# A change to a kernel

A Trainium2 kernel in raw Bass. Each change is traced through the code before it is run; then its result is given, and at the end why.

## The inputs

From the reference program:

~~~python
kernel_name = 'mk_macaron_d1_jaxref_r4_6227c6'
_drawn_inputs = setup_inputs
def setup_inputs(seed: int=0):
    np.random.seed(seed)
    _w = jnp.asarray
    def _L0_attn_setup():
        import jax, jax.numpy as jnp
        import numpy as np
        LAMBDA_0 = 1.0
        EPS = 1e-06
        key = jax.random.key(seed)
        ks = jax.random.split(key, 5)
        B, T, D, H = (4, 512, 256, 128)
        x = jax.random.normal(ks[0], (B, T, D), dtype=jnp.float32)
        Wq = jax.random.normal(ks[1], (H, D), dtype=jnp.float32) * D ** (-0.5)
        Wk = jax.random.normal(ks[2], (H, D), dtype=jnp.float32) * D ** (-0.5)
        Wv = jax.random.normal(ks[3], (H, D), dtype=jnp.float32) * D ** (-0.5)
        Wo = jax.random.normal(ks[4], (D, H), dtype=jnp.float32) * H ** (-0.5)
        bq = jnp.zeros((H,), jnp.float32)
        bk = jnp.zeros((H,), jnp.float32)
        bv = jnp.zeros((H,), jnp.float32)
        bo = jnp.zeros((D,), jnp.float32)
        return {'x': x, 'Wq': Wq, 'bq': bq, 'Wk': Wk, 'bk': bk, 'Wv': Wv, 'bv': bv, 'Wo': Wo, 'bo': bo}
    _L0_attn_in = _L0_attn_setup()
    def _L0_ffn_setup():
        import jax, jax.numpy as jnp
        import numpy as np
        EMB = 256
        FF = 4 * EMB
        def _ternary(w):
            scale = jnp.maximum(jnp.mean(jnp.abs(w)), 1e-08)
            w_t = jnp.clip(jnp.round(w / scale), -1.0, 1.0)
            return w + jax.lax.stop_gradient(w_t - w)
        key = jax.random.key(seed)
        kx, k1, k2, kb1, kb2 = jax.random.split(key, 5)
        x = jax.random.normal(kx, (4, 512, EMB), dtype=jnp.float32)
        lim1 = 1.0 / np.sqrt(EMB)
        lim2 = 1.0 / np.sqrt(FF)
        W1 = jax.random.uniform(k1, (FF, EMB), jnp.float32, -lim1, lim1)
        b1 = jax.random.uniform(kb1, (FF,), jnp.float32, -lim1, lim1)
        W2 = jax.random.uniform(k2, (EMB, FF), jnp.float32, -lim2, lim2)
        b2 = jax.random.uniform(kb2, (EMB,), jnp.float32, -lim2, lim2)
        return {'x': x, 'W1': W1, 'b1': b1, 'W2': W2, 'b2': b2}
    _L0_ffn_in = _L0_ffn_setup()
    _d = {'L0_attn_x': _L0_attn_in['x'], 'L0_attn_Wq': _L0_attn_in['Wq'], 'L0_attn_bq': _L0_attn_in['bq'], 'L0_attn_Wk': _L0_attn_in['Wk'], 'L0_attn_bk': _L0_attn_in['bk'], 'L0_attn_Wv': _L0_attn_in['Wv'], 'L0_attn_bv': _L0_attn_in['bv'], 'L0_attn_Wo': _L0_attn_in['Wo'], 'L0_attn_bo': _L0_attn_in['bo'], 'L0_ffn_W1': _L0_ffn_in['W1'], 'L0_ffn_b1': _L0_ffn_in['b1'], 'L0_ffn_W2': _L0_ffn_in['W2'], 'L0_ffn_b2': _L0_ffn_in['b2']}
    _x0 = _d['L0_attn_x']
    _d['L0_attn_x'] = jax.random.normal(jax.random.fold_in(jax.random.key(seed), 1), (8, 1024, 256), dtype=_x0.dtype)
    del _x0
    return _d
def setup_inputs(seed=0):
    import zlib
    import numpy as np
    out = dict(_drawn_inputs(seed))
    spreads = {'L0_attn_bq': (0.0, 0.1),
     'L0_attn_bk': (0.0, 0.1),
     'L0_attn_bv': (0.0, 0.1),
     'L0_attn_bo': (0.0, 2.0)}
    factors = {'L0_ffn_b1': 8.0, 'L0_ffn_b2': 200.0}
    for name, (base, spread) in spreads.items():
        noise = np.random.default_rng([zlib.crc32(name.encode()), seed]).standard_normal(out[name].shape)
        drawn = base * np.exp(spread * noise) if base else spread * noise
        out[name] = jnp.asarray(drawn.astype(out[name].dtype))
    for name, factor in factors.items():
        out[name] = (out[name] * factor).astype(out[name].dtype)
    return out
~~~

## The kernel

This version passes the check below. Parts that the changes do not touch are left out, as marked.

~~~python
from contextlib import ExitStack
import concourse.bass as bass
from concourse import mybir
F32 = mybir.dt.float32
F16 = mybir.dt.float16
ALU = mybir.AluOpType
ACT = mybir.ActivationFunctionType
AX_X = mybir.AxisListType.X
P = 128
BATCH, T, D = 8, 1024, 256
H = 128
FF = 1024
# ... lines 13 to 18 left out
CHUNKS = T // P
NP = BATCH * CHUNKS
GROUP = 4
NG = NP // GROUP
LN_EPS = 1e-5
NORM_EPS = 1e-6
W = 32
RW = W // 2
NW = P // W
# ... lines 28 to 30 left out
class Step:
    def __init__(self, pair, parity):
        self.pair, self.s, self.n = pair, parity, pair * 2 + parity
    def later(self, k):
        p = self.s + k
        return Step(self.pair + p // 2, p % 2)
# ... lines 37 to 44 left out
def is_first(st):
    return isinstance(st.n, int) and st.n == 0
def is_last(st, count):
    return isinstance(st.n, int) and st.n == count - 1
def prepare(nc, ctx, a, c):
    def sb(name, shape, dt=F32):
        return ctx.enter_context(nc.sbuf_tensor(name, shape, dt))
# ... lines 52 to 55 left out
    c.ident = sb("ident", [P, P])
    c.ident16 = sb("ident16", [P, P], F16)
    c.causal = sb("causal", [P, P])
# ... lines 59 to 64 stand in the diff
        def sem(name):
            return own.enter_context(nc.semaphore(name))
        raw = [tmp("w1_raw", [P, DC * FF]), tmp("w2_raw", [P, FC * D])]
# ... lines 68 to 76 left out
        ps = own.enter_context(nc.psum_tensor("mean_psum", [P, 2], F32))
# ... lines 78 to 85 left out
        with nc.Block() as block:
            @block.sync
            def _(sp):
                sp.dma_start(raw[0][:].rearrange("p (c f) -> p c f", c=DC),
                             a["W1T"].rearrange("(c p) f -> p c f", p=P)).then_inc(w_in[0], 16)
                sp.dma_start(raw[1][:].rearrange("p (c d) -> p c d", c=FC),
                             a["W2T"].rearrange("(c p) d -> p c d", p=P)).then_inc(w_in[1], 16)
                sp.dma_start(c.b1[:], a["b1"]).then_inc(small_in, 16)
                sp.dma_start(b2_rows[:], a["b2"].partition_broadcast(P)).then_inc(small_in, 16)
                sp.wait_ge(small_in, 32)
            @block.scalar
            def _(act):
                for i in range(2):
                    act.wait_ge(w_in[i], 16)
                    nc.scalar.activation(absw[:, i], raw[i][:], ACT.Abs).then_inc(abs_done, 1)
                act.wait_ge(small_in, 32)
                nc.scalar.mul(c.hb2[:], b2_rows[:], 0.5)
            @block.gpsimd
            def _(pool_):
                nc.gpsimd.memset(mean_w[:], 1.0 / (FF * D)).then_inc(consts, 1)
                nc.gpsimd.memset(c.ident[:], 0.0).then_inc(pool, 1)
                nc.gpsimd.memset(c.causal[:], 1.0).then_inc(pool, 1)
                nc.gpsimd.memset(c.minus_half[:], -0.5)
                nc.gpsimd.memset(c.eps[:], LN_EPS)
                nc.gpsimd.memset(c.plus_half[:], 0.5)
                pool_.wait_ge(pool, 2)
                nc.gpsimd.affine_select(out=c.ident[:], in_=c.ident[:], compare_op=ALU.not_equal, fill=1.0,
                                        base=0, pattern=[[1, P]], channel_multiplier=-1).then_inc(pool, 1)
                nc.gpsimd.affine_select(out=c.causal[:], in_=c.causal[:], compare_op=ALU.is_ge, fill=0.0,
# ... lines 115 to 120 stand in the diff
                def link(ins):
                    n[0] += 1
                    ins.then_inc(dve, 1)
                    v.wait_ge(dve, n[0])
                for i in range(2):
                    v.wait_ge(abs_done, i + 1)
                    link(nc.vector.tensor_reduce(part[:, i], absw[:, i].rearrange("p (a b) -> p a b", b=64),
                                                 AX_X, ALU.add))
                    nc.vector.tensor_reduce(colsum[:, i:i + 1], part[:, i], AX_X, ALU.add).then_inc(sums_done, 1)
                v.wait_ge(mean_done, 1)
                link(nc.vector.tensor_scalar(thr[:, 0], ps[:], 1e-8, 0.5, ALU.max, ALU.mult))
                link(nc.vector.tensor_scalar(thr[:, 1], thr[:, 0], -1.0, None, ALU.mult))
                for i in range(2):
                    nc.vector.tensor_scalar(above[:, i], raw[i][:], thr[:, 0, i:i + 1], None, ALU.is_gt)
                    link(nc.vector.tensor_scalar(below[:, i], raw[i][:], thr[:, 1, i:i + 1], None, ALU.is_lt))
                for i in range(2):
                    nc.vector.tensor_tensor(tern[i], above[:, i], below[:, i], ALU.subtract)
            @block.tensor
            def _(pe):
                pe.wait_ge(consts, 1)
                pe.wait_ge(sums_done, 2)
                nc.tensor.matmul(ps[:], mean_w[:], colsum[:], start=True, stop=True).then_inc(mean_done, 1)
def feed_forward(nc, name, src, dst, c):
    x_v = src.rearrange("(n p t) d -> n p t d", p=P, t=BT)
    o_v = dst.rearrange("(n p t) d -> n p t d", p=P, t=BT)
    with ExitStack() as ctx:
        def sb(what, shape, dt=F32):
            return ctx.enter_context(nc.sbuf_tensor(f"{name}_{what}", shape, dt))
        def psum(what, shape, dt=F32):
            return ctx.enter_context(nc.psum_tensor(f"{name}_{what}", shape, dt))
        def sem(what):
            return ctx.enter_context(nc.semaphore(f"{name}_{what}"))
# ... lines 153 to 191 left out
        with nc.Block() as block:
            @block.sync
            def _(sp):
                def load(st):
                    if not (isinstance(st.n, int) and st.n < 2):
                        wait(sp, xn_done, st.n - 1)
                        wait(sp, xb_done, st.n - 1)
                    sp.dma_start(x[st.s][:], x_v[st.n]).then_inc(x_in[st.s], 16)
                def step(st):
                    if two_ahead(st):
                        load(st.later(2))
                load(Step(0, 0))
                load(Step(0, 1))
                run(sp, step)
            @block.vector
            def _(v):
                def stats(st):
                    v.wait_ge(x_in[st.s], 16 * (st.pair + 1))
                    for t in range(BT):
                        i = nc.vector.bn_stats(bn[:, t], x[st.s][:, t])
                    i.then_inc(bn_done, 1)
                    v.wait_ge(bn_done, st.n + 1)
                    wait(v, rstd_done, st.n)
                    nc.vector.memset(gate[:], 0.0)
                    for t in range(BT):
                        i = nc.vector.bn_aggr(mv[:, t], bn[:, t])
                    i.then_inc(stats_done, 1)
# ... lines 219 to 226 left out
                def rest(st, f):
                    v.wait_ge(g_done, FC * st.n + f + 1)
                    if f == 0:
                        wait(v, y_done, BT * (st.n - 1)) if not is_first(st) else None
                    nc.vector.tensor_tensor(hl[st.s][:, f], ps_h[f % 4][:], hh[st.s][:, f],
                                            ALU.subtract).then_inc(hl_done, 1)
                def copy_xT(st):
                    v.wait_ge(tr_done, st.n + 1)
                    wait(v, h_done, FC * (st.n - 1)) if not is_first(st) else None
# ... lines 236 to 245 left out
                def step(st):
                    first, last, prev = is_first(st), is_last(st, NBLOCK), st.later(-1)
                    if not last:
                        normalise(st.later(1))
                    for f in range(FC):
# ... lines 251 to 255 left out
                        if f == 6 and two_ahead(st):
                            stats(st.later(2))
                    if not first:
                        finish(prev, BT - 1)
                stats(Step(0, 0))
                normalise(Step(0, 0))
                stats(Step(0, 1))
# ... lines 263 to 266 left out
            @block.gpsimd
            def _(pool):
# ... lines 269 to 278 left out
                def add_bias(st):
                    pool.wait_ge(x_in[st.s], 16 * (st.pair + 1))
                    wait(pool, xo_done, BT * (st.n - 1)) if not is_first(st) else None
# ... lines 282 to 294 left out
            @block.scalar
            def _(act):
                def high(st):
                    act.wait_ge(xn_done, st.n + 1)
                    wait(act, tr_done, st.n)
                    nc.scalar.activation(xh[:], xn[:], ACT.Copy).then_inc(xh_done, 1)
                def gelu(st, f):
                    act.wait_ge(h_done, FC * st.n + f + 1)
                    if f == 0:
                        wait(act, y_done, BT * (st.n - 1)) if not is_first(st) else None
# ... lines 305 to 324 left out
            @block.tensor
            def _(pe):
                def turn(st):
                    pe.wait_ge(xh_done, st.n + 1)
                    pe.wait_ge(xl_done, st.n + 1)
                    wait(pe, xT_done, 2 * st.n)
                    for i, part in enumerate((xh, xl)):
                        for d in range(DC):
                            for t in range(BT):
                                ins = nc.tensor.transpose(ps_t[i][:, d, t * P:(t + 1) * P],
                                                          part[:, t, d * P:(d + 1) * P], c.ident16[:])
                    ins.then_inc(tr_done, 1)
                def first_product(st, f):
                    if f == 0:
                        pe.wait_ge(xT_done, 2 * (st.n + 1))
                    if not (is_first(st) and f < 4):
# ... lines 341 to 348 left out
                def second_product(st, t, half):
                    if t == 0 and half == 0:
                        pe.wait_ge(hl_done, FC * (st.n + 1))
                    if half == 0 and not (is_first(st) and t < 2):
                        pe.wait_ge(xo_done, BT * st.n + t - 1)
                    for f in range(half * FC // 2, (half + 1) * FC // 2):
# ... lines 355 to 357 left out
                    if half:
                        ins.then_inc(y_done, 1)
                def step(st):
                    first, last, prev = is_first(st), is_last(st, NBLOCK), st.later(-1)
                    for f in range(FC):
# ... lines 363 to 365 left out
                        if f == 5 and not last:
                            turn(st.later(1))
                    if not first:
                        second_product(prev, BT - 1, 1)
                turn(Step(0, 0))
                run(pe, step)
                for t in range(BT):
                    for half in range(2):
                        second_product(Step((NBLOCK - 1) // 2, (NBLOCK - 1) % 2), t, half)
def project(nc, x1, m, c, a):
# ... lines 376 to 379 left out
    with ExitStack() as ctx:
        def sb(what, shape, dt=F32):
            return ctx.enter_context(nc.sbuf_tensor(f"proj_{what}", shape, dt))
        def psum(what, shape, dt=F32):
            return ctx.enter_context(nc.psum_tensor(f"proj_{what}", shape, dt))
        def sem(what):
            return ctx.enter_context(nc.semaphore(f"proj_{what}"))
# ... lines 387 to 408 left out
        ps_a = psum("ps_a", [P, HC, DC, P])
        ps_q = [psum(f"ps_q{i}", [P, 512]) for i in range(2)]
        ps_x = [psum(f"ps_x{i}", [P, HC, P]) for i in range(2)]
# ... lines 412 to 418 stand in the diff
        ve_done = sem("ve_done")
        rstd_done = sem("rstd_done")
        xn_done = sem("xn_done")
# ... lines 422 to 444 left out
        with nc.Block() as block:
            @block.sync
            def _(sp):
                def load(st):
                    if not (isinstance(st.n, int) and st.n < 2):
                        wait(sp, xn_done, st.n - 1)
                    sp.dma_start(x[st.s][:], x_v[st.n]).then_inc(x_in[st.s], 16)
                def store(st):
                    lo, hi = HC * st.s, HC * st.s + HC
                    sp.wait_ge(vs_done, st.n + 1)
                    sp.dma_start(vs_v[st.pair, :, lo:hi], vs[st.s][:]).then_inc(stored[st.s], 16)
                    sp.wait_ge(qT_done, st.n + 1)
                    sp.dma_start(qT_v[st.pair, :, lo:hi], qT[st.s][:]).then_inc(stored[st.s], 16)
                    sp.wait_ge(uT_done, st.n + 1)
                    sp.dma_start(uT_v[st.pair, :, lo:hi], uT[st.s][:]).then_inc(stored[st.s], 16)
# ... lines 460 to 468 stand in the diff
            @block.vector
            def _(v):
                def stats(st):
                    v.wait_ge(x_in[st.s], 16 * (st.pair + 1))
                    for t in range(HC):
                        i = nc.vector.bn_stats(bn[:, t], x[st.s][:, t])
                    i.then_inc(bn_done, 1)
                    v.wait_ge(bn_done, st.n + 1)
                    wait(v, rstd_done, st.n)
                    nc.vector.memset(gate[:], 0.0)
                    for t in range(HC):
                        i = nc.vector.bn_aggr(mv[:, t], bn[:, t])
                    i.then_inc(stats_done, 1)
# ... lines 482 to 488 left out
                def add_bias(st, j):
                    if j == 0 and not is_first(st):
# ... lines 491 to 508 left out
                    nc.vector.tensor_scalar(norm_eps[:], norm[:], NORM_EPS, None, ALU.add).then_inc(norm_eps_done, 1)
                    v.wait_ge(norm_eps_done, st.n + 1)
                    nc.vector.reciprocal(rnorm[:], norm_eps[:]).then_inc(rnorm_done, 1)
# ... lines 512 to 517 stand in the diff
                        return
                    wait(v, kk_done, HC * st.n + j)
                    nc.vector.tensor_tensor(m.KK[:, bass.ds(st.pair + (chunk + 1) * BATCH, 1), :],
                                            ps_p[:, j:j + 1], m.KK[:, bass.ds(st.pair + chunk * BATCH, 1), :],
                                            ALU.add).then_inc(kk_done, 1)
                def step(st):
# ... lines 524 to 535 left out
                    stage(st, 1, stats)
                    bias_(2)
                    sums(2)
                    dot(0)
                    dot(1)
                    sums(3)
# ... lines 542 to 553 stand in the diff
                def rsqrt(st):
                    pool.wait_ge(stats_done, st.n + 1)
                    nc.gpsimd.tensor_tensor(ve[:], mv[:, :, 1], c.eps[:], ALU.add).then_inc(ve_done, 1)
# ... lines 557 to 568 left out
                                            ALU.mult).then_inc(vs_done, 1)
                def step(st):
                    stage(st, 1, rsqrt)
# ... lines 572 to 588 stand in the diff
                def copy_aT(st):
                    act.wait_ge(ta_done, st.n + 1)
                    if not is_first(st):
                        wait(act, q_done, HC * (st.n - 1))
                    for i in range(2):
                        nc.scalar.activation(aT[st.s][:, 2 * i:2 * i + 2], ps_a[:, 2 * i:2 * i + 2],
                                             ACT.Copy).then_inc(aT_done, 1)
# ... lines 596 to 603 left out
                def scale_u(st):
                    act.wait_ge(rnorm_done, st.n + 1)
                    if not is_first(st):
                        wait(act, p_done, st.n - 1)
                    for j in range(HC):
                        i = nc.scalar.activation(u[st.s][:, j], qkv[st.s][:, j, H:2 * H], ACT.Copy,
                                                 scale=rnorm[:, j:j + 1])
                    i.then_inc(u_done, 1)
                def copy_qu(st):
                    act.wait_ge(tx_done, st.n + 1)
                    wait(act, stored[st.s], 48 * st.pair)
                    nc.scalar.activation(qT[st.s][:], ps_x[0][:], ACT.Copy).then_inc(qT_done, 1)
                    nc.scalar.activation(uT[st.s][:], ps_x[1][:], ACT.Copy).then_inc(uT_done, 1)
# ... lines 617 to 627 left out
            @block.tensor
            def _(pe):
# ... lines 630 to 636 left out
                def product(st, j):
                    if j == 0:
                        pe.wait_ge(aT_done, 2 * (st.n + 1))
                    if not (is_first(st) and j < 2):
# ... lines 641 to 670 left out
LEAF_IN, LEAF_OUT, TURN_N, SCHUR, FIRST, ROWS, COLUMNS = (
    "leaf in", "leaf out", "turn n", "schur", "first", "rows", "columns")
PLAN = [(LEAF_IN, 0, 32), (LEAF_OUT, 0, 32), (SCHUR, 0, 32),
        (LEAF_IN, 32, 32), (TURN_N, 0, 32), (FIRST, 0, 32), (LEAF_OUT, 32, 32), (COLUMNS, 0, 32), (SCHUR, 0, 64),
        (LEAF_IN, 64, 32), (TURN_N, 32, 32), (ROWS, 0, 32), (FIRST, 0, 64), (LEAF_OUT, 64, 32), (SCHUR, 64, 32),
        (LEAF_IN, 96, 32), (TURN_N, 64, 32), (FIRST, 64, 32), (LEAF_OUT, 96, 32), (COLUMNS, 64, 32)]
END = {"rows": [(TURN_N, 96, 32), (ROWS, 64, 32), (ROWS, 0, 64)], "columns": [(COLUMNS, 0, 64)]}
BANKS = 6
def groups_of(w):
    n = 512 // w
    return n, NP // n
def bank_users(kind, w):
    count = groups_of(w)[1]
    if kind == LEAF_OUT:
        return ["act"] * 4 + ["dve"]
    if kind == SCHUR:
        return ["act"] + ["act", "dve"] * (count - 1) + ["dve"]
    return ["act"] * {LEAF_IN: 1, TURN_N: 4}.get(kind, count)
class Fills:
    def __init__(self, plan):
        self.start, self.users = [], []
        for kind, _, w in plan:
            self.start.append(len(self.users))
            self.users += bank_users(kind, w)
    def emptied(self, n, engine):
        return self.users[:n].count(engine)
def y_fill(g):
# ... lines 698 to 704 stand in the diff
        def sb(what, shape, dt=F32):
            return ctx.enter_context(nc.sbuf_tensor(f"{name}_{what}", shape, dt))
        def psum(what, shape, dt=F32):
            return ctx.enter_context(nc.psum_tensor(f"{name}_{what}", shape, dt))
        def sem(what):
            return ctx.enter_context(nc.semaphore(f"{name}_{what}"))
        KK, Tn, Tt, dinv, ndinv = m.KK, m.Tn, m.Tt, m.dinv, m.ndinv
        prod = sb("rank_one", [P, RW, W])
        mult = [sb(f"multipliers{i}", [P, W]) for i in range(2)]
        dl = sb("lane_dinv", [P, W])
        Y = [sb(f"Y{i}", [P, 512]) for i in range(2)]
        YV = {w: sb(f"Yd_and_V{w}", [P, NP, w]) for w in (32, 64)}
        ps_lane = psum("ps_lane", [P, 2, 512])
        M = ps_lane[:].rearrange("p a (b x) -> p (a b) x", x=2 * W)
        ps = [psum(f"ps{i}", [P, 512]) for i in range(BANKS)]
        lane_reset = sem("lane_reset")
        leaf_in = sem("leaf_in")
        row_done = sem("lane_row")
        chain = sem("lane_chain")
        leaf_done = sem("leaf_done")
        filled = sem("bank_filled")
# ... lines 726 to 731 stand in the diff
            return o // W
# ... lines 733 to 738 stand in the diff
                def note(ins):
                    links[0] += 1
                    ins.then_inc(chain, 1)
# ... lines 742 to 748 stand in the diff
                            shape = [NP, W - 1 - j]
                            i = nc.vector.scalar_tensor_tensor(
                                out=mult[j % 2][lanes, j + 1 - h:W - h], in0=R[lanes, j, j + 1:W], scalar=-1.0,
# ... lines 752 to 755 left out
                    for h in range(2):
                        i = nc.vector.tensor_copy(R[h * NP:(h + 1) * NP, 0, :W + 1], M[0:NP, 0, :W + 1])
                    i.then_inc(row_done, 1)
                    v.wait_ge(row_done, W * r + 1)
                    inverse = note(nc.vector.reciprocal(dl[:, 0:1], R[:, 0, 0:1]))
                    v.wait_ge(chain, inverse)
                    scaled = multipliers(0)
                    for j in range(W - 1):
                        v.wait_ge(chain, scaled)
                        own = ((j + 1) % 2) * NP
                        window = slice(j + 1, W + j + 2)
                        for h in range(2):
                            lanes = slice(h * NP, (h + 1) * NP)
                            i = nc.vector.scalar_tensor_tensor(
                                out=R[lanes, j + 1, window], in0=R[lanes, j, window],
                                scalar=mult[j % 2][lanes, j + 1 - h:j + 2 - h],
                                in1=M[own:own + NP, (j + 1) // 2, window], op0=ALU.mult, op1=ALU.add)
                        i.then_inc(row_done, 1)
                        r0 = (j + 2) // 2
                        n = RW - r0
                        window = slice(j + 1, W + j + 1)
                        shape = [P, n, W]
                        if n:
                            v.wait_ge(chain, links[0])
                            i = nc.vector.tensor_tensor(prod[:, :n],
                                                        mult[j % 2][:, 2 * r0::2].unsqueeze(2).to_broadcast(shape),
                                                        R[:, j:j + 1, window].to_broadcast(shape), ALU.mult)
                            product = note(i)
                        v.wait_ge(row_done, W * r + j + 2)
                        i = nc.vector.reciprocal(dl[:, j + 1:j + 2], R[:, j + 1, j + 1:j + 2])
                        if j == W - 2:
# ... lines 787 to 789 left out
                        if n:
                            v.wait_ge(chain, product)
                            note(nc.vector.tensor_tensor(M[:, r0:r0 + 1, window], M[:, r0:r0 + 1, window],
# ... lines 793 to 795 left out
                        if n > 1:
                            note(nc.vector.tensor_tensor(M[:, r0 + 1:, window], M[:, r0 + 1:, window],
                                                         prod[:, 1:n], ALU.add))
                def leaf_out(index, o):
                    n = fills.start[index] + 4
                    v.wait_ge(filled, n + 1)
                    nc.vector.tensor_copy(dinv[span(o, W)], ps[n % BANKS][0:W, 0:NP])
                    nc.vector.tensor_scalar(ndinv[span(o, W)], ps[n % BANKS][0:W, 0:NP], -1.0, None,
                                            ALU.mult).then_inc(dve_emptied, 1)
                def schur(index, o, w):
                    n, count = groups_of(w)
                    b1, b2 = span(o, w), span(o + w, w)
                    def scale(g):
                        pr = slice(g * n, g * n + n)
# ... lines 810 to 813 left out
                    def update(g):
                        pr = slice(g * n, g * n + n)
                        fill = fills.start[index] + s_fill(g, count)
                        v.wait_ge(filled, fill + 1)
                        nc.vector.tensor_tensor(KK[b2, pr, b2],
                                                ps[fill % BANKS][b2].rearrange("i (p j) -> i p j", p=n),
# ... lines 820 to 826 left out
                for index, (kind, o, w) in enumerate(plan):
                    if kind == LEAF_IN:
                        leaf(index, o)
                    elif kind == LEAF_OUT:
                        leaf_out(index, o)
                    elif kind == SCHUR:
                        schur(index, o, w)
            @block.scalar
            def _(act):
                def empty(fill, dst, src):
# ... lines 837 to 843 stand in the diff
                    for q in range(4):
                        fill, at = first + q, o + 8 * q
                        empty(fill, Tt[span(o, W), :, at:at + 8],
                              ps[fill % BANKS][0:W].rearrange("j (i p) -> j p i", i=8))
                    if leaf_number(o) + 1 < NW:
                        act.wait_ge(leaf_done, leaf_number(o) + 1)
                        reset_lanes()
                def turn_n(first, o):
                    for q in range(4):
                        fill, at = first + q, o + 8 * q
                        empty(fill, Tn[span(o, W), :, at:at + 8],
                              ps[fill % BANKS][0:W].rearrange("i (j p) -> i p j", j=8))
                def schur(first, o, w):
                    for g in range(groups_of(w)[1]):
                        fill = first + y_fill(g)
                        empty(fill, Y[g % 2][span(o, w)], ps[fill % BANKS][span(o, w)])
                def block_out(first, w, at, dst):
                    n, count = groups_of(w)
                    for g in range(count):
                        fill = first + g
                        empty(fill, dst(slice(g * n, g * n + n)),
                              ps[fill % BANKS][at].rearrange("i (p j) -> i p j", p=n))
                reset_lanes()
                for index, (kind, o, w) in enumerate(plan):
                    first, b1, b2 = fills.start[index], span(o, w), span(o + w, w)
                    if kind == LEAF_IN:
                        leaf_in_(first)
                    elif kind == LEAF_OUT:
                        leaf_out(first, o)
                    elif kind == TURN_N:
                        turn_n(first, o)
                    elif kind == SCHUR:
                        schur(first, o, w)
                    elif kind == FIRST:
                        block_out(first, w, b2, lambda pr: YV[w][b2, pr])
                    elif kind == ROWS:
                        block_out(first, w, b2, lambda pr: Tn[b2, pr, b1])
                    else:
                        block_out(first, w, b1, lambda pr: Tt[b1, pr, b2])
            @block.tensor
            def _(pe):
                def free(fill):
                    last = fill - BANKS
# ... lines 887 to 890 left out
                    return ps[fill % BANKS]
# ... lines 892 to 894 left out
                def leaf_in_(first, o):
                    b = span(o, W)
                    pe.wait_ge(lane_reset, leaf_number(o) + 1)
                    to = free(first)
                    for j in range(RW):
                        i = nc.tensor.transpose(to[0:NP, j * W:(j + 1) * W], KK[b, :, o + 2 * j + 1], c.ident[b, b])
                    i.then_inc(filled, 1)
                    for j in range(RW):
                        i = nc.tensor.transpose(M[0:NP, j, 0:W], KK[b, :, o + 2 * j], c.ident[b, b])
                    i.then_inc(leaf_in, 1)
                def turn(fill, source):
                    to = free(fill)
                    for k in range(8):
                        i = nc.tensor.transpose(to[0:W, k * NP:(k + 1) * NP], source(k), c.ident[0:NP, 0:NP])
                    i.then_inc(filled, 1)
                def leaf_out(first, o):
# ... lines 911 to 923 stand in the diff
                    def reduce_right(g):
                        fill = first + y_fill(g)
                        to = free(fill)
                        for k in range(n):
                            p = g * n + k
                            i = nc.tensor.matmul(to[b1, k * w:(k + 1) * w], Tt[b1, p, b1], KK[b1, p, b2],
# ... lines 930 to 933 left out
                    for g in range(count):
# ... lines 935 to 938 left out
                        fill = first + s_fill(g, count)
                        to = free(fill)
# ... lines 941 to 944 left out
                def products(first, w, at, left, right):
                    n, count = groups_of(w)
                    all_emptied(first)
                    for g in range(count):
                        to = free(first + g)
                        for k in range(n):
                            p = g * n + k
                            i = nc.tensor.matmul(to[at, k * w:(k + 1) * w], left(p), right(p), start=True, stop=True)
# ... lines 953 to 958 stand in the diff
                    elif kind == LEAF_OUT:
                        leaf_out(first, o)
                    elif kind == TURN_N:
                        turn_n(first, o)
                    elif kind == SCHUR:
                        schur(index, first, o, w)
                    elif kind == FIRST:
                        products(first, w, b2, lambda p: YV[w][b1, p], lambda p: Tn[b1, p, b1])
                    elif kind == ROWS:
                        products(first, w, b2, lambda p: Tt[b2, p, b2], lambda p: YV[w][b2, p])
                    else:
                        products(first, w, b1, lambda p: YV[w][b2, p], lambda p: Tt[b2, p, b2])
def gram(nc, m, c):
    uT_v, UA_v = (y.rearrange("(g k) i j -> g i k j", k=GROUP) for y in (m.uT, m.UA))
    with ExitStack() as ctx:
        def sb(what, shape, dt=F32):
            return ctx.enter_context(nc.sbuf_tensor(f"gram_{what}", shape, dt))
        def psum(what):
            return [ctx.enter_context(nc.psum_tensor(f"gram_{what}{i}", [P, GROUP, P], F32)) for i in range(2)]
        def sem(what):
            return ctx.enter_context(nc.semaphore(f"gram_{what}"))
        group = [P, GROUP, P]
        uTa, uTb, Td, A, WW, UA = ([sb(f"{x}{s}", group) for s in range(2)]
                                   for x in ("uT_for_w", "uT_for_g", "Td", "A", "W", "UA"))
# ... lines 983 to 989 left out
        with nc.Block() as block:
            @block.sync
            def _(sp):
# ... lines 993 to 1003 left out
                def step(st):
# ... lines 1005 to 1007 left out
                    if not is_first(st):
# ... lines 1009 to 1015 left out
            @block.vector
            def _(v):
                def scale(st):
                    if not is_first(st):
                        wait(v, a_done, st.n - 1)
                    nc.vector.tensor_tensor(Td[st.s][:], m.Tn[:, bass.ds(st.n * GROUP, GROUP), :],
                                            m.dinv[:, bass.ds(st.n * GROUP, GROUP)].unsqueeze(2).to_broadcast(group),
                                            ALU.mult).then_inc(td_done, 1)
                def copy_w(st):
                    v.wait_ge(w_done, st.n + 1)
                    if not is_first(st):
# ... lines 1027 to 1034 left out
                def step(st):
# ... lines 1036 to 1038 left out
                    if not is_first(st):
# ... lines 1040 to 1043 left out
            @block.scalar
            def _(act):
                def copy_a(st):
                    act.wait_ge(a_done, st.n + 1)
                    if not is_first(st):
                        wait(act, w_done, st.n - 1)
                    nc.scalar.activation(A[st.s][:], ps_a[st.s][:], ACT.Copy).then_inc(A_done, 1)
                def copy_ua(st):
                    act.wait_ge(u_done, st.n + 1)
                    wait(act, stored[st.s], 16 * st.pair)
                    nc.scalar.activation(UA[st.s][:], ps_u[st.s][:], ACT.Copy).then_inc(UA_done, 1)
                def step(st):
                    if not is_last(st, NG):
                        copy_a(st.later(1))
                    if not is_first(st):
                        copy_ua(st.later(-1))
                copy_a(Step(0, 0))
                steps(act, NG, step)
                copy_ua(Step(NG // 2 - 1, 1))
            @block.tensor
            def _(pe):
                def inverse(st):
                    pe.wait_ge(td_done, st.n + 1)
                    if not is_first(st):
                        wait(pe, A_done, st.n - 1)
                    for k in range(GROUP):
                        i = nc.tensor.matmul(ps_a[st.s][:, k], Td[st.s][:, k], m.Tn[:, bass.ds(st.n * GROUP + k, 1), :],
                                             start=True, stop=True)
                    i.then_inc(a_done, 1)
                def times_u(st):
                    pe.wait_ge(ua_in[st.s], 16 * (st.pair + 1))
                    pe.wait_ge(A_done, st.n + 1)
                    if not is_first(st):
# ... lines 1077 to 1080 left out
                def products(st):
                    pe.wait_ge(ub_in[st.s], 16 * (st.pair + 1))
                    pe.wait_ge(W_done, st.n + 1)
                    if not is_first(st):
# ... lines 1085 to 1092 left out
                def step(st):
# ... lines 1094 to 1096 left out
                    if not is_first(st):
# ... lines 1098 to 1101 left out
def outputs(nc, x1, x2, m, c, a):
    x_v, o_v = (y.rearrange("(b c t) d -> c t b d", b=BATCH, t=P) for y in (x1, x2))
    UA_v, qT_v, vs_v = (y.rearrange("(g k) i j -> g i k j", k=GROUP) for y in (m.UA, m.qT, m.vs))
    with ExitStack() as ctx:
        def sb(what, shape, dt=F32):
            return ctx.enter_context(nc.sbuf_tensor(f"out_{what}", shape, dt))
        def psum(what, shape):
            return ctx.enter_context(nc.psum_tensor(f"out_{what}", shape, F32))
        def sem(what):
            return ctx.enter_context(nc.semaphore(f"out_{what}"))
        group = [P, GROUP, P]
        wide = [P, GROUP, D]
        UA, qT, v0, vd, zT, zn, sc, oT, M = ([sb(f"{x}{s}", group) for s in range(2)]
                                             for x in ("UA", "qT", "v", "v_over_d", "zT", "z", "scores", "oT", "M"))
# ... lines 1116 to 1129 left out
        with nc.Block() as block:
            @block.sync
            def _(sp):
                def load(st, tiles, src, landed, used):
                    if not (isinstance(st.n, int) and st.n < 2):
                        wait(sp, used, st.n - 1)
                    sp.dma_start(tiles[st.s][:], src).then_inc(landed[st.s], 16)
                def load_ua(st):
                    load(st, UA, UA_v[st.n], UA_in, z_done)
                def load_rest(st):
                    load(st, v0, vs_v[st.n], v_in, vd_done)
                    load(st, qT, qT_v[st.n], q_in, o_done)
                    load(st, x, x_v[st.pair, :, GROUP * st.s:GROUP * st.s + GROUP], x_in, xb_done)
                def step(st):
                    if not is_last(st, NG):
                        load_ua(st.later(1))
                        load_rest(st.later(1))
                sp.dma_start(wo[:], a["WoT"]).then_inc(w_in, 16)
                sp.dma_start(bo[:], a["bo"].partition_broadcast(P)).then_inc(w_in, 16)
                load_ua(Step(0, 0))
                load_rest(Step(0, 0))
                steps(sp, NG, step)
            @block.gpsimd
            def _(pool):
                def scale_v(st):
                    pool.wait_ge(v_in[st.s], 16 * (st.pair + 1))
                    pool.wait_ge(dcol_done, st.n + 1)
                    if not is_first(st):
                        wait(pool, m_done, st.n - 1)
                    nc.gpsimd.tensor_tensor(vd[st.s][:], v0[st.s][:], dcol[st.s][:].unsqueeze(2).to_broadcast(group),
                                            ALU.mult).then_inc(vd_done, 1)
                def add_bias(st):
                    pool.wait_ge(x_in[st.s], 16 * (st.pair + 1))
                    if not is_first(st):
                        wait(pool, xo_done, st.n - 1)
                    nc.gpsimd.tensor_tensor(xb[st.s][:], x[st.s][:], bo[:].unsqueeze(1).to_broadcast(wide),
                                            ALU.add).then_inc(xb_done, 1)
                def step(st):
                    if not is_last(st, NG):
                        scale_v(st.later(1))
                    add_bias(st)
                pool.wait_ge(w_in, 32)
                scale_v(Step(0, 0))
                steps(pool, NG, step)
            @block.vector
            def _(v):
                def pick_d(st):
                    if not is_first(st):
# ... lines 1178 to 1180 left out
                def mask(st):
                    v.wait_ge(s_done, st.n + 1)
                    if not is_first(st):
# ... lines 1184 to 1186 left out
                def update(st):
                    v.wait_ge(m_done, st.n + 1)
                    nc.vector.tensor_tensor(M[st.s][:], ps_m[:], M[st.s][:], ALU.add).then_inc(M_done, 1)
# ... lines 1190 to 1194 left out
                def step(st):
# ... lines 1196 to 1198 left out
                    if not is_first(st):
                        residual(st.later(-1))
                    update(st)
                for s in range(2):
                    nc.vector.memset(M[s][:], 0.0).then_inc(M_zero, 1)
# ... lines 1204 to 1207 left out
            @block.scalar
            def _(act):
                def copy(st, dst, src, made, used, done):
                    act.wait_ge(made, st.n + 1)
                    if not is_first(st):
                        wait(act, used, st.n - 1)
                    nc.scalar.activation(dst[st.s][:], src[:], ACT.Copy).then_inc(done, 1)
                def store(st):
                    act.wait_ge(xo_done, st.n + 1)
                    act.dma_start(o_v[st.pair, :, GROUP * st.s:GROUP * st.s + GROUP], xo[st.s][:]
                                  ).then_inc(stored[st.s], 16)
                def step(st):
                    if not is_last(st, NG):
                        copy(st.later(1), zT, ps_z, z_done, n_done, zT_done)
                    copy(st, zn, ps_n, n_done, m_done, zn_done)
                    if not is_first(st):
                        store(st.later(-1))
                    copy(st, oT, ps_o, o_done, r_done, oT_done)
                copy(Step(0, 0), zT, ps_z, z_done, n_done, zT_done)
                steps(act, NG, step)
                store(Step(NG // 2 - 1, 1))
                for s in range(2):
                    act.wait_ge(stored[s], 16 * NG // 2)
            @block.tensor
            def _(pe):
                def z_product(st):
                    pe.wait_ge(UA_in[st.s], 16 * (st.pair + 1))
                    wait(pe, zT_done, st.n)
                    for k in range(GROUP):
                        i = nc.tensor.matmul(ps_z[:, k], UA[st.s][:, k], m.Tt[:, bass.ds(st.n * GROUP + k, 1), :],
# ... lines 1238 to 1250 left out
                def attend(st):
# ... lines 1252 to 1254 left out
                    if is_first(st):
# ... lines 1256 to 1258 left out
                    for k in range(GROUP):
                        nc.tensor.matmul(ps_o[:, k], vd[st.s][:, k], sc[st.s][:, k], start=True, stop=False)
                        i = nc.tensor.matmul(ps_o[:, k], M[st.s][:, k], qT[st.s][:, k], start=False, stop=True)
# ... lines 1262 to 1273 left out
                def step(st):
# ... lines 1275 to 1277 left out
                    if not is_first(st):
# ... lines 1279 to 1286 left out
def macaron(nc, a, out):
    def dram(name, shape):
        return nc.dram_tensor(name, shape, F32, kind="Internal").ap()
    x1, x2 = dram("x1_scratch", (TOKENS, D)), dram("x2_scratch", (TOKENS, D))
    m = Names()
    m.qT, m.uT, m.vs, m.UA = (dram(f"{n}_scratch", (NP, P, P)) for n in ("qT", "uT", "vs", "UA"))
    with ExitStack() as ctx:
        c = Names()
        prepare(nc, ctx, a, c)
        feed_forward(nc, "ffn1", a["x"], x1, c)
# ... lines 1297 to 1308 stand in the diff
    import numpy as np
    import concourse.bacc as bacc
    from concourse import mybir as _mybir
# ... lines 1312 to 1326 left out
    for k, v in laid.items():
        arrays[f"in_{k}"] = np.ascontiguousarray(v)
        aps[k] = nc.dram_tensor(f"in_{k}", v.shape, _mybir.dt.from_np(v.dtype), kind="ExternalInput").ap()
    out = nc.dram_tensor("out_x", (TOKENS, D), F32, kind="ExternalOutput").ap()
# ... lines 1331 to 1333 left out
~~~

## The check

Each version is built for the chip and then run in the instruction-level simulator with its race detector on. The run must end, and the outputs must be finite and agree with the reference within bounds. A version can fail by a data race, a semaphore race, a deadlock, NaN or inf, wrong values, a read of memory that it has not written, or a refusal by the build. The simulator fills memory that was never written with NaN and refuses most reads of bytes that still belong to an earlier tile.

## Change 1, to the kernel above

~~~diff
--- before.py
+++ after.py
@@ -59,6 +59,8 @@
     c.minus_half = sb("minus_half", [P, BT])
     c.eps = sb("ln_eps", [P, BT])
     c.plus_half = sb("plus_half", [P, BT])
+    c.R = [sb(f"lane_rows{i}", [P, W, 2 * W]) for i in range(2)]
+    c.lane_ident = sb("lane_ident", [P, RW, W])
     with ExitStack() as own:
         def tmp(name, shape, dt=F32):
             return own.enter_context(nc.sbuf_tensor(name, shape, dt))
@@ -115,6 +117,14 @@
                                         base=0, pattern=[[1, P]], channel_multiplier=-1)
                 pool_.wait_ge(pool, 3)
                 nc.gpsimd.tensor_copy(c.ident16[:], c.ident[:])
+                nc.gpsimd.memset(c.lane_ident[:], 0.0)
+                for i in range(2):
+                    nc.gpsimd.memset(c.R[i][:], 0.0).then_inc(pool, 1)
+                pool_.wait_ge(pool, 5)
+                for h in range(2):
+                    half = c.lane_ident[h * NP:(h + 1) * NP]
+                    nc.gpsimd.affine_select(out=half, in_=half, compare_op=ALU.not_equal, fill=1.0, base=h,
+                                            pattern=[[2, RW], [-1, W]], channel_multiplier=0)
             @block.vector
             def _(v):
                 n = [0]
@@ -412,7 +422,6 @@
         ps_p = psum("ps_p", [P, HC, P])
         w_in = sem("w_in")
         x_in = [sem(f"x_in{s}") for s in range(2)]
-        lane_zero = sem("lane_zero")
         kk_start = sem("kk_start")
         bn_done = sem("bn_done")
         stats_done = sem("stats_done")
@@ -460,9 +469,9 @@
                 def step(st):
                     stage(st, 1, load)
                     stage(st, -2, store)
+                load(Step(0, 0))
                 sp.dma_start(w[:], a["WqkvT"].rearrange("(c p) n -> p c n", p=P)).then_inc(w_in, 16)
                 sp.dma_start(bias[:], a["bqkv"].partition_broadcast(P)).then_inc(w_in, 16)
-                load(Step(0, 0))
                 run(sp, step)
                 for s in range(2):
                     sp.wait_ge(stored[s], 48 * NSTEP // 2)
@@ -512,6 +521,8 @@
                 def prefix(st, j):
                     if j == 0:
                         v.wait_ge(p_done, st.n + 1)
+                        if is_first(st):
+                            v.wait_ge(kk_start, 1)
                     chunk = HC * st.s + j
                     if chunk == CHUNKS - 1:
                         nc.vector.memset(no_sum[:], 0.0).then_inc(kk_done, 1)
@@ -542,12 +553,11 @@
                     dot(2)
                     bias_(3)
                     dot(3)
+                stats(Step(0, 0))
                 for b in range(BATCH):
                     i = nc.vector.tensor_copy(m.KK[:, b], c.ident[:])
                 i.then_inc(kk_start, 1)
-                v.wait_ge(kk_start, 1)
                 v.wait_ge(w_in, 32)
-                stats(Step(0, 0))
                 run(v, step)
             @block.gpsimd
             def _(pool):
@@ -572,17 +582,6 @@
                     stage(st, -1, root)
                     stage(st, -1, scale_v)
                 rsqrt(Step(0, 0))
-                nc.gpsimd.memset(m.Tn[:], 0.0)
-                nc.gpsimd.memset(m.Tt[:], 0.0)
-                for i in range(2):
-                    nc.gpsimd.memset(m.R[i][:], 0.0)
-                nc.gpsimd.memset(m.lane_ident[:], 0.0).then_inc(lane_zero, 1)
-                pool.wait_ge(lane_zero, 1)
-                for h in range(2):
-                    half = m.lane_ident[h * NP:(h + 1) * NP]
-                    nc.gpsimd.affine_select(out=half, in_=half, compare_op=ALU.not_equal, fill=1.0, base=h,
-                                            pattern=[[2, RW], [-1, W]], channel_multiplier=0).then_inc(lane_zero, 1)
-                pool.wait_ge(lane_zero, 3)
                 run(pool, step)
             @block.scalar
             def _(act):
@@ -698,7 +697,7 @@
     return max(2 * g - 1, 0)
 def s_fill(g, count):
     return min(2 * g + 2, 2 * count - 1)
-def factorise(nc, name, end, m, c):
+def factorise(nc, name, end, clear, m, c):
     plan = PLAN + END[end]
     fills = Fills(plan)
     with ExitStack() as ctx:
@@ -726,6 +725,7 @@
         act_emptied = sem("act_emptied")
         dve_emptied = sem("dve_emptied")
         yd_done = sem("yd_done")
+        zeros = sem("zeros")
         def span(o, w):
             return slice(o, o + w)
         def leaf_number(o):
@@ -733,6 +733,15 @@
         def yds_before(index):
             return sum(groups_of(w)[1] for kind, _, w in plan[:index] if kind == SCHUR)
         with nc.Block() as block:
+            @block.gpsimd
+            def _(pool):
+                for i in range(NW - 1 if clear else 0):
+                    rows, cols = span(i * W, W), slice((i + 1) * W, P)
+                    nc.gpsimd.memset(Tn[rows, :, cols], 0.0).then_inc(zeros, 1)
+                    pool.wait_ge(zeros, 2 * i + 1)
+                    rows, cols = span((i + 1) * W, W), slice(0, (i + 1) * W)
+                    nc.gpsimd.memset(Tt[rows, :, cols], 0.0).then_inc(zeros, 1)
+                    pool.wait_ge(zeros, 2 * i + 2)
             @block.vector
             def _(v):
                 links = [0]
@@ -742,7 +751,7 @@
                     return links[0]
                 def leaf(index, o):
                     r = leaf_number(o)
-                    R = m.R[r % 2]
+                    R = c.R[r % 2]
                     def multipliers(j):
                         for h in range(2):
                             lanes = slice(h * NP, (h + 1) * NP)
@@ -837,7 +846,7 @@
                     act.wait_ge(filled, fill + 1)
                     nc.scalar.activation(dst, src, ACT.Copy).then_inc(act_emptied, 1)
                 def reset_lanes():
-                    nc.scalar.activation(M[:, :, W:], m.lane_ident[:], ACT.Copy).then_inc(lane_reset, 1)
+                    nc.scalar.activation(M[:, :, W:], c.lane_ident[:], ACT.Copy).then_inc(lane_reset, 1)
                 def leaf_in_(fill):
                     empty(fill, M[NP:, :, 0:W], ps[fill % BANKS][0:NP].rearrange("p (r x) -> p r x", x=W))
                 def leaf_out(first, o):
@@ -911,13 +920,13 @@
                     r = leaf_number(o)
                     for q in range(4):
                         pe.wait_ge(row_done, W * r + 8 * q + 8)
-                        turn(first + q, lambda k: m.R[r % 2][0:NP, 8 * q + k, W:])
+                        turn(first + q, lambda k: c.R[r % 2][0:NP, 8 * q + k, W:])
                     to = free(first + 4)
                     pe.wait_ge(leaf_done, r + 1)
                     nc.tensor.transpose(to[0:W, 0:NP], dl[0:NP], c.ident[0:NP, 0:NP]).then_inc(filled, 1)
                 def turn_n(first, o):
                     for q in range(4):
-                        turn(first + q, lambda k: m.R[leaf_number(o) % 2][0:NP, :, W + 8 * q + k])
+                        turn(first + q, lambda k: c.R[leaf_number(o) % 2][0:NP, :, W + 8 * q + k])
                 def schur(index, first, o, w):
                     n, count = groups_of(w)
                     b1, b2 = span(o, w), span(o + w, w)
@@ -953,6 +962,8 @@
                         i.then_inc(filled, 1)
                 for index, (kind, o, w) in enumerate(plan):
                     first, b1, b2 = fills.start[index], span(o, w), span(o + w, w)
+                    if clear and (kind, w) == (SCHUR, 2 * W):
+                        pe.wait_ge(zeros, 2 * (NW - 1))
                     if kind == LEAF_IN:
                         all_emptied(first)
                         leaf_in_(first, o)
@@ -1297,12 +1308,10 @@
         with ExitStack() as own:
             m.KK, m.Tn, m.Tt = (own.enter_context(nc.sbuf_tensor(n, [P, NP, P], F32)) for n in ("KK", "Tn", "Tt"))
             m.dinv, m.ndinv = (own.enter_context(nc.sbuf_tensor(n, [P, NP], F32)) for n in ("dinv", "minus_dinv"))
-            m.R = [own.enter_context(nc.sbuf_tensor(f"lane_rows{i}", [P, W, 2 * W], F32)) for i in range(2)]
-            m.lane_ident = own.enter_context(nc.sbuf_tensor("lane_ident", [P, RW, W], F32))
             project(nc, x1, m, c, a)
-            factorise(nc, "inv", "rows", m, c)
+            factorise(nc, "inv", "rows", True, m, c)
             gram(nc, m, c)
-            factorise(nc, "ldl", "columns", m, c)
+            factorise(nc, "ldl", "columns", False, m, c)
             outputs(nc, x1, x2, m, c, a)
         feed_forward(nc, "ffn2", x2, out, c)
 def kernel(**inputs):
~~~

### Trace

**Step 1. Hunks in order.**
- H1 adds `c.R` (two tiles of [P, 32, 64] fp32) and `c.lane_ident` ([P, 16, 32] fp32) to the outer context.
- H2 clears them in `prepare` on gpsimd, with two more increments of `pool`, a wait for 5, and two `affine_select`s.
- H3 drops `lane_zero`.
- H4 issues `load(Step(0, 0))` before the weight DMAs.
- H5 adds `v.wait_ge(kk_start, 1)` in the first `prefix`.
- H6 moves `stats(Step(0, 0))` ahead of the `KK` copies and drops the wait on `kk_start`.
- H7 removes the clears of `Tn`, `Tt`, `R`, `lane_ident` and the `lane_zero` waits.
- H8 to H10 add `clear`, the semaphore `zeros` and a gpsimd body with six memsets.
- H11 to H13 rename `m.R` and `m.lane_ident` to `c.*`.
- H14 has TensorE wait for `zeros` 6 before the schur of width 64.
- H15 drops the old allocations and passes True, then False.

**Step 2. Space and scope (H1, H15).** `c.R` takes 2 × 32 × 64 × 4 = 16384 bytes and `c.lane_ident` takes 2048. While `KK`, `Tn` and `Tt` are live the sum is unchanged. `prepare` and both `feed_forward` calls gain 18 KiB, but `feed_forward` never holds the three 32 KiB matrices. The new tiles enter `ctx` before `with ExitStack() as own`, so the nesting holds.

**Step 3. `pool` in `prepare` (H2).** The memsets of `ident` and `causal` give 2, and the ident select gives 3. The causal select carries no increment: its printed tail ends `channel_multiplier=-1)`. The two `R` memsets then give 4 and 5, so `pool_.wait_ge(pool, 5)` is reachable and needs exactly every increment.

**Step 4. Is the `lane_ident` memset finished before the selects read it?** It has no increment of its own. Each Q7 core takes its share in queue order, and an instruction completes only once all eight cores are done. Completion of the later `R[1]` memset therefore implies that every core has finished `lane_ident`. This uses the increment and wait that the Trainium skill's GPSIMD Engine Reference asks for, not bare program order.

**Step 5. The selects.** The halves are partitions 0:64 and 64:128, disjoint. The value is h + 2r − x, with pattern [[2, 16], [-1, 32]] over a [64, 16, 32] operand, as in the removed code. They carry no increment, and their first reader is `reset_lanes`, in a later Block. `c.ident16` is likewise written without an increment and used in the next Block, so the Block's end supplies that order.

**Step 6. Do the `R` zeros survive until use?** Nothing printed between `prepare` and `factorise` names `c.R`. In `leaf`, row 0 gets columns 0 to 32, and row j + 1 gets columns j + 1 to W + j + 1. For j = 0 that is 1 to 33, for j = 15 it is 16 to 48, and for j = 30 it is 31 to 63. Every leaf writes the same windows, so the upper triangle of the right half stays zero through both factorisations.

**Step 7. Project start (H3, H4, H6).** `x_in[0]` and `w_in` are separate semaphores, and `w_in` still reaches 32. The vector queue waits for `x_in[0]` 16, then for `bn_done` 1, and passes `rstd_done` 0. Nothing it awaits depends on the copies it now issues afterwards, so no cycle forms. `v.wait_ge(w_in, 32)` still precedes `run`.

**Step 8. `KK` seed (H5).** The eight copies fill slots 0 to 7, chunk 0 of each batch. The first `prefix` reads slot 0, now behind `kk_start` 1. Pair 1 reads slot 1 later on the same queue, covered by the same wait. Could the peeling in the unseen `run` make `is_first` false at the true first step? Before any `prefix`, the vector queue has also passed `v.wait_ge(norm_eps_done, st.n + 1)`, raised by a VectorE instruction issued after the copies on a strict FIFO queue. That orders the seed either way.

**Step 9. Waits that left with H7.** `lane_zero` 1 and 3 stood between `rsqrt(0)` and the loop, so `rsqrt(1)` now follows closely and rewrites `ve`. It waits for `stats_done` 2. The vector queue raises that only after `wait(v, rstd_done, 1)`, so the first `rsqrt` has delivered its result. This closes the reuse without the removed waits.

**Step 10. Coverage of the memsets (H10).** For i = 0 they clear `Tn[0:32, :, 32:128]` and `Tt[32:64, :, 0:32]`. For i = 1 they clear `Tn[32:64, :, 64:128]` and `Tt[64:96, :, 0:64]`. For i = 2 they clear `Tn[64:96, :, 96:128]` and `Tt[96:128, :, 0:96]`. This is every block above the diagonal of `Tn` and below that of `Tt`. Starts are 0, 32, 64 and 96, all in SBUF. The own waits run 1 to 6, each after its increment.

**Step 11. Do they collide with ScalarE?** ScalarE writes `Tn` diagonal blocks (`turn_n`) and `Tn[b2, pr, b1]` below them. It writes `Tt` diagonal blocks and `Tt[b1, pr, b2]` above them. The byte sets are disjoint from the cleared ones in both matrices. The rows interleave in a partition, but no element is shared.

**Step 12. Who reads the zeros first?** The width 32 entries before `(SCHUR, 0, 64)` read only diagonal blocks of T: `Tt[b1, p, b1]`, `Tn[b1, p, b1]` and `Tt[b2, p, b2]` at width 32. The schur of width 64 reads `Tt[0:64, p, 0:64]`, including rows 32:64, columns 0:32. The wait for 2 × 3 = 6 stands before its dispatch. `(FIRST, 0, 64)` and `(ROWS, 0, 64)` follow on the same TensorE queue. The schur lines left out fall after the wait too.

**Step 13. Is any formerly zero block now unwritten when read?** `Tt[0:64, :, 64:128]` is neither cleared nor written by the "rows" plan. Its printed reads never touch it: `(ROWS, 0, 64)` reads `Tt[64:128, p, 64:128]`. Printed `gram` lines use `m.Tn`, whose lower blocks come from `(ROWS, 0, 32)`, `(ROWS, 64, 32)` and `(ROWS, 0, 64)`, and whose diagonals come from four `TURN_N`s. The "columns" plan writes that `Tt` block through `(COLUMNS, 0, 64)` before `outputs` reads whole `Tt` rows. Some product lines in `gram` are left out, but no printed line gives them `Tt`.

**Step 14. Second call, clear False.** The gpsimd body runs zero trips, and TensorE skips the wait, so nothing hangs. The zero blocks persist: no printed `gram` line writes `Tn` or `Tt`, and the plan writes only the other triangles. `FIRST` at width 64 reads `Tn[0:32, :, 32:64]`, still zero.

**Step 15. Weighing.** No certain or schedule-dependent fault was found. The riskiest new access is TensorE's read of `Tt[32:64, p, 0:32]` while gpsimd clears concurrently. `pe.wait_ge(zeros, 2 * (NW - 1))` closes it, because 6 is the full count. Residual risk lies in left-out readers of `Tt` and in the empty gpsimd body at build. The forecast is a pass.

Verdict before the run: it passes the check (chance of passing: 89 in 100).

### Result

The version passed the check.

## Why change 1 passed

A near version failed with a data race:

~~~text
RaceCondition: Serialization hazard (Pool instruction with Q7 core 0 writing SBUF partitions 64-79 then Pool instruction with Q7 core 4 writing SBUF partitions 64-79): the earlier instruction is Pool instruction #17 and engine Pool is only synchronized with Pool instructions through #15 when the current instruction issues; two Q7 cores both reading, or both writing, the same 16 SBUF partitions at the same time can corrupt data and hang the Pool engine (seen on trn2 hardware). Make the Pool engine wait for the earlier instruction's completion before it issues the current one.
Earlier instruction:
[cut]
~~~

From that version to this one:

~~~diff
--- before.py
+++ after.py
@@ -118,12 +118,12 @@
                 pool_.wait_ge(pool, 3)
                 nc.gpsimd.tensor_copy(c.ident16[:], c.ident[:])
-                nc.gpsimd.memset(c.lane_ident[:], 0.0).then_inc(pool, 1)
-                pool_.wait_ge(pool, 4)
+                nc.gpsimd.memset(c.lane_ident[:], 0.0)
+                for i in range(2):
+                    nc.gpsimd.memset(c.R[i][:], 0.0).then_inc(pool, 1)
+                pool_.wait_ge(pool, 5)
                 for h in range(2):
                     half = c.lane_ident[h * NP:(h + 1) * NP]
                     nc.gpsimd.affine_select(out=half, in_=half, compare_op=ALU.not_equal, fill=1.0, base=h,
                                             pattern=[[2, RW], [-1, W]], channel_multiplier=0)
-                for i in range(2):
-                    nc.gpsimd.memset(c.R[i][:], 0.0)
             @block.vector
             def _(v):
~~~

The place most easily broken is the Pool order in `prepare`. The settled rule, with the message, is that Q7 cores are counted from an operand's start partition. The `affine_select` with h = 1 starts at partition 64, so its core 0 writes partitions 64-79. A full-height memset starts at 0, so its core 4 writes those same partitions.

In the near version both selects followed `pool_.wait_ge(pool, 4)`, and `nc.gpsimd.memset(c.R[i][:], 0.0)` came straight after them with no wait. The message names core 0 and then core 4 on 64-79, synchronized only through #15. Likely #15 is the `lane_ident` memset, #17 the h = 1 select, and the later instruction the first `R` memset. The buffers differ, so the hazard is one of cores and partitions, not of shared bytes.

Here both `R` memsets come first. They and the `lane_ident` memset start at partition 0, so each core keeps its own 16 partitions. `pool_.wait_ge(pool, 5)` then holds the selects until the memsets are complete. The selects write 0:64 and 64:128, which share no partition, and no Pool instruction follows them in the Block. In `factorise` the memsets start at 0, 32, 64 and 96, and `pool.wait_ge(zeros, 2 * i + 1)` and `pool.wait_ge(zeros, 2 * i + 2)` separate each pair.

On a chip. No chip run of this version is shown, and a pass in the simulator leaves that open.

The trace in hindsight. The forecast was right. Steps 3 and 4 decided it for `prepare`: the wait for 5 needs every increment and covers the `lane_ident` memset. Step 10 found the waits after each of the six memsets. The trace never compared Q7 cores across different start partitions, so it closed the selects by disjoint halves and the memsets by their waits without naming the hazard that `pool_.wait_ge(pool, 5)` prevents. Step 15 ranked the `Tt` read as riskiest instead. Step 13 rested partly on left-out `gram` lines, and step 5 on the Block's end for order. The pass settles, for the simulator, the doubts about left-out `Tt` readers and the empty gpsimd body at build.

To carry over. When Pool instructions are added or reordered, compare the start partitions of neighbours even if their buffers differ. Where different cores would write the same 16 partitions, look for a wait on the earlier instruction's completion between them.
